# A change to a kernel

A Trainium2 kernel in raw Bass. Each change is traced through the code before it is run; then its result is given, and at the end why.

## The reference

~~~python
import numpy as np
import jax
import jax.numpy as jnp
def _softmax(x, axis=-1):
    return jax.nn.softmax(x, axis=axis)
def _gelu(x):
    return jax.nn.gelu(x, approximate=True)
def _silu(x):
    return jax.nn.silu(x)
def _sigmoid(x):
    return jax.nn.sigmoid(x)
def _layernorm(x, axis=-1, eps=1e-05):
    m = jnp.mean(x, axis=axis, keepdims=True)
    v = jnp.var(x, axis=axis, keepdims=True)
    return (x - m) / jnp.sqrt(v + eps)
def _scatter_add(tgt, idx, src, axis=0):
    return tgt.at[idx].add(src)
def _segment_sum(src, seg, n):
    return jax.ops.segment_sum(src, seg, n)
kernel_name = 'mk_adj_resnorm_d1_adj_r2_6f2131'
def setup_inputs(seed: int=0):
    np.random.seed(seed)
    _w = jnp.asarray
    def _rec_inputs():
        import jax
        import jax.numpy as jnp
        _gk = jax.random.key(seed)
        x = 0.5 + 0.2887 * jax.random.normal(jax.random.fold_in(_gk, 1), (4096, 256), jnp.float32)
        _a = jax.random.bernoulli(jax.random.fold_in(_gk, 2), 0.00195312, (4096, 4096))
        _a = jnp.logical_or(_a, jnp.eye(4096, dtype=bool))
        _af = _a.astype(jnp.float32)
        _af = _af * jax.random.uniform(jax.random.fold_in(_gk, 3), (4096, 4096), jnp.float32, 0.05, 1)
        adj = _af
        return (x, adj)
    x, adj = _rec_inputs()
    def _L0_gnn_setup():
        import jax, jax.numpy as jnp
        import numpy as np
        N = 4096
        IN_C = 256
        OUT_C = 256
        key = jax.random.key(seed)
        k1, k2, k3 = jax.random.split(key, 3)
        adj_matrix = jax.random.uniform(k1, (N, N), dtype=jnp.float32)
        x = jax.random.uniform(k2, (N, IN_C), dtype=jnp.float32)
        weight = jax.random.uniform(k3, (IN_C, OUT_C), dtype=jnp.float32) / 4 - 0.125
        return {'x': x, 'adj_matrix': adj_matrix, 'weight': weight}
    _L0_gnn_all = _L0_gnn_setup()
    _L0_gnn_in = {k: v for k, v in _L0_gnn_all.items() if k in ('weight',)}
    del _L0_gnn_all
    return {'x': x, 'adj': adj, 'L0_gnn_weight': _L0_gnn_in['weight']}
def reference(x, adj, L0_gnn_weight):
    import jax
    import jax.numpy as jnp
    def _L0_gnn_ref(x, adj_matrix, weight):
        import jax, jax.numpy as jnp
        import numpy as np
        N = 4096
        IN_C = 256
        OUT_C = 256
        n = adj_matrix.shape[0]
        deg = jnp.sum(adj_matrix, axis=1)
        dinv = (deg + 1.0) ** (-0.5)
        aug = dinv[:, None] * (adj_matrix + jnp.eye(n, dtype=adj_matrix.dtype)) * dinv[None, :]
        return jax.nn.relu(aug @ x @ weight)
    x = _layernorm(x + _L0_gnn_ref(x, adj, L0_gnn_weight), axis=-1)
    return x
_drawn_inputs = setup_inputs
def setup_inputs(seed=0):
    import zlib
    import numpy as np
    out = dict(_drawn_inputs(seed))
    spreads = {}
    factors = {}
    for name, (base, spread) in spreads.items():
        noise = np.random.default_rng([zlib.crc32(name.encode()), seed]).standard_normal(out[name].shape)
        drawn = base * np.exp(spread * noise) if base else spread * noise
        out[name] = jnp.asarray(drawn.astype(out[name].dtype))
    for name, factor in factors.items():
        out[name] = (out[name] * factor).astype(out[name].dtype)
    return out
~~~

## The kernel

This version passes the check below.

~~~python
import concourse.bass as bass
from concourse import mybir
from contextlib import ExitStack
P = 128
N = 4096
C = 256
CT = C // P
R = 512
T = R // P
B = N // R
BLK = T * R
HALF = BLK // 2
EPS = 1e-5
RAW_SLOTS = 4
SPLIT_SLOTS = 2
NAT_SLOTS = 2
XT_SLOTS = 2
X_SLOTS = 4
EARLY = 3
def tri(k):
    return k * (k + 1) // 2
PHASE1 = tri(B)
TOTAL = B * B
def upper(k):
    return sum(B - 1 - r for r in range(k))
def schedule():
    rows = [(k, tri(k), 0, k + 1) for k in range(B)]
    rows += [(k, PHASE1 + upper(k), k + 1, B - 1 - k) for k in range(B - 1)]
    return rows
def nat_turns(k):
    left, slots = B - 1 - k, k - 1
    turns = [left // slots + (i < left % slots) for i in range(slots)]
    return turns + [0] * (k + 1 - slots)
def build(nc, at, nat, xt, w, x, out):
    f32 = mybir.dt.float32
    f32r = mybir.dt.float32r
    ALU = mybir.AluOpType
    ACT = mybir.ActivationFunctionType
    AX = mybir.AxisListType
    ctx = ExitStack()
    with ctx:
        def sb(name, shape, dt=f32):
            return ctx.enter_context(nc.sbuf_tensor(name, shape, dt))
        def bank(name):
            return ctx.enter_context(nc.psum_tensor(name, [P, 512], f32))
        def sem(name):
            return ctx.enter_context(nc.semaphore(name))
        raw = sb("raw", [P, RAW_SLOTS * BLK + R])
        hi = sb("hi", [P, SPLIT_SLOTS * BLK], f32r)
        lo = sb("lo", [P, SPLIT_SLOTS * BLK], f32r)
        hi_f = hi[:, :].bitcast(f32)
        natx = sb("natx", [P, NAT_SLOTS * BLK])
        y = sb("y", [P, N // P, 2, C], f32r)
        y_f = y[:, :, :, :].bitcast(f32)
        xw = sb("xw", [P, N // P, C])
        colsum = sb("colsum", [P, BLK])
        folded = sb("folded", [P, R])
        xts = sb("xts", [P, XT_SLOTS, CT, R])
        ws = sb("ws", [P, CT, C])
        ones = sb("ones", [P, 1])
        ident = sb("ident", [P, P])
        natsum = sb("natsum", [P, B, T, B])
        natdeg = sb("natdeg", [P, T])
        deg = sb("deg", [P, T])
        root = sb("root", [P, T])
        inv = sb("inv", [P, T])
        tmp = sb("tmp", [P, T])
        dinv = sb("dinv", [P, N // P])
        stats = sb("stats", [P, T, 6])
        moments = sb("moments", [P, T, 2])
        var = sb("var", [P, T])
        rstd = sb("rstd", [P, T])
        zbanks = [[bank(f"z{s}{c}") for c in range(CT)] for s in range(2)]
        side = [bank(f"side{h}") for h in range(2)]
        deg_bank = bank("degsum")
        w_loaded = sem("w_loaded")
        xt_loaded = [sem(f"xt_loaded{s}") for s in range(XT_SLOTS)]
        raw_loaded = [sem(f"raw_loaded{s}") for s in range(RAW_SLOTS)]
        nat_loaded = [sem(f"nat_loaded{s}") for s in range(NAT_SLOTS)]
        x_loaded = [sem(f"x_loaded{s}") for s in range(X_SLOTS)]
        stored = [sem(f"stored{s}") for s in range(X_SLOTS)]
        raw_ready = sem("raw_ready")
        ident_zero = sem("ident_zero")
        ident_ready = sem("ident_ready")
        consts = sem("consts")
        xw_done = sem("xw_done")
        xw_copied = sem("xw_copied")
        diag_ready = sem("diag_ready")
        hi_ready = sem("hi_ready")
        lo_ready = sem("lo_ready")
        halves_used = sem("halves_used")
        summed = sem("summed")
        fold_done = sem("fold_done")
        nat_summed = sem("nat_summed")
        deg_summed = sem("deg_summed")
        var_ready = sem("var_ready")
        root_ready = sem("root_ready")
        dinv_ready = sem("dinv_ready")
        yhi_ready = sem("yhi_ready")
        y_ready = sem("y_ready")
        z_copied = sem("z_copied")
        z_added = sem("z_added")
        turned = sem("turned")
        relu_done = sem("relu_done")
        normed = sem("normed")
        step = sem("step")
        DIAG = [tri(k) + k for k in range(B)]
        ROWS = schedule()
        FINISH = [B - 1] + list(range(B - 1))
        LAST = [ROWS[B - 1 + e][1] + ROWS[B - 1 + e][3] - 1 for e in range(B)]
        SUMMED = [tri(k - 1) + max(j, 1) if k else 0 for k in range(B) for j in range(k + 1)]
        def raw_at(n, a=0, size=BLK):
            return raw[:, bass.ds((n % RAW_SLOTS) * BLK + a, size)]
        def split_at(tensor, n, a=0, size=BLK):
            return tensor[:, bass.ds((n % SPLIT_SLOTS) * BLK + a, size)]
        def zt(k):
            return xw[:, k * T:(k + 1) * T, :].rearrange("p t c -> p (t c)").rearrange(
                "p (c r) -> p c r", c=CT)
        def xslot(e):
            s = e % X_SLOTS
            return natx[:, s * T * C:(s + 1) * T * C].rearrange("p (t c) -> p t c", c=C)
        def relu_slot(e):
            return xts[:, e % XT_SLOTS, :, :].rearrange("p c r -> p (c r)").rearrange(
                "p (t c) -> p t c", c=C)
        def sweep(eng, start, stop, body):
            if stop - start >= 3:
                with eng.Fori(start, stop) as n:
                    body(n)
            else:
                for n in range(start, stop):
                    body(n)
        block = ctx.enter_context(nc.Block())
        @block.sync
        def _(sp):
            sp.dma_start(ws[:, :, :], w).then_inc(w_loaded, 16)
            def load_xt(b):
                if b >= XT_SLOTS:
                    sp.wait_ge(xw_done, 2 * (b - XT_SLOTS) + 2)
                sp.dma_start(xts[:, b % XT_SLOTS, :, :], xt[b]).then_inc(xt_loaded[b % XT_SLOTS], 16)
            def load_raw(n):
                if n >= RAW_SLOTS:
                    sp.wait_ge(lo_ready, 2 * (n - RAW_SLOTS) + 2)
                    if 1 <= n - RAW_SLOTS < tri(EARLY):
                        sp.wait_ge(summed, SUMMED[n - RAW_SLOTS])
                sp.dma_start(raw_at(n), at[n]).then_inc(raw_loaded[n % RAW_SLOTS], 16)
            def load_nat(m):
                if m >= NAT_SLOTS:
                    sp.wait_ge(nat_summed, m - NAT_SLOTS + 1)
                s = m % NAT_SLOTS
                sp.dma_start(natx[:, s * BLK:(s + 1) * BLK], nat[m]).then_inc(nat_loaded[s], 16)
            load_xt(0)
            load_xt(1)
            for k in range(B):
                if k < EARLY:
                    for j in range(k + 1):
                        load_raw(tri(k) + j)
                    for i in range(B - 1 - k):
                        load_nat(upper(k) + i)
                        if k == 0 and i + XT_SLOTS < B:
                            load_xt(i + XT_SLOTS)
                else:
                    m = upper(k)
                    for j, turns in enumerate(nat_turns(k)):
                        load_raw(tri(k) + j)
                        for _ in range(turns):
                            load_nat(m)
                            m += 1
            sp.wait_ge(nat_summed, upper(B))
            def load_x(e):
                if e >= X_SLOTS:
                    sp.wait_ge(stored[e % X_SLOTS], 16 * (e // X_SLOTS))
                sp.dma_start(xslot(e), x[FINISH[e]]).then_inc(x_loaded[e % X_SLOTS], 16)
            def store(e):
                sp.wait_ge(normed, T * (e + 1))
                sp.dma_start(out[FINISH[e]], xslot(e)).then_inc(stored[e % X_SLOTS], 16)
            for e in range(X_SLOTS):
                load_x(e)
            n = PHASE1
            for e in range(B):
                stop = min(TOTAL, LAST[e] + RAW_SLOTS + 5)
                for i in range(n, stop):
                    load_raw(i)
                n = max(n, stop)
                store(e)
                if e + X_SLOTS < B:
                    load_x(e + X_SLOTS)
            for s in range(X_SLOTS):
                sp.wait_ge(stored[s], 16 * len(range(s, B, X_SLOTS)))
        @block.gpsimd
        def _(pool):
            nc.gpsimd.memset(ident[:, :], 0.0).then_inc(ident_zero, 1)
            pool.wait_ge(ident_zero, 1)
            nc.gpsimd.affine_select(out=ident[:, :], in_=ident[:, :], compare_op=ALU.not_equal, fill=1.0,
                                    base=0, pattern=[[-1, P]], channel_multiplier=1).then_inc(ident_ready, 1)
            with pool.Fori(0, TOTAL // RAW_SLOTS) as i:
                for s in range(RAW_SLOTS):
                    pool.wait_ge(raw_loaded[s], 16 * (i + 1))
                    pool.sem_inc(raw_ready, 1)
        @block.scalar
        def _(act):
            def round_hi(n):
                act.wait_ge(raw_ready, n + 1)
                for h in range(2):
                    if not isinstance(n, int) or n >= SPLIT_SLOTS:
                        act.wait_ge(halves_used, 2 * (n - SPLIT_SLOTS) + h + 1)
                    nc.scalar.activation(split_at(hi, n, h * HALF, HALF), raw_at(n, h * HALF, HALF),
                                         ACT.Copy).then_inc(hi_ready, 1)
            def round_diag(k):
                act.wait_ge(diag_ready, k + 1)
                round_hi(DIAG[k])
            def sum_nat(k, i):
                m = upper(k) + i
                s = m % NAT_SLOTS
                act.wait_ge(nat_loaded[s], 16 * (m // NAT_SLOTS + 1))
                if m == 0:
                    act.wait_ge(consts, 1)
                for t in range(T):
                    a = natx[:, s * BLK + t * R:s * BLK + (t + 1) * R]
                    last = nc.scalar.activation(a, a, ACT.Copy, accum_out=natsum[:, k, t, i:i + 1])
                last.then_inc(nat_summed, 1)
            def copy_xw(b):
                for h in range(2):
                    act.wait_ge(xw_done, 2 * b + h + 1)
                    nc.scalar.activation(xw[:, b * T + 2 * h:b * T + 2 * h + 2, :], side[h][:, :],
                                         ACT.Copy).then_inc(xw_copied, 1)
            def take_root(i, src):
                act.wait_ge(var_ready, i + 1)
                nc.scalar.activation(root[:, :], src[:, :], ACT.Sqrt).then_inc(root_ready, 1)
            def hi_of_y(k):
                act.wait_ge(dinv_ready, k + 1)
                for t in range(k * T, (k + 1) * T):
                    nc.scalar.activation(y[:, t, 0, :], xw[:, t, :], ACT.Copy,
                                         scale=dinv[:, t:t + 1]).then_inc(yhi_ready, 1)
            def copy_z(k):
                act.wait_ge(halves_used, 2 * DIAG[k] + 2)
                act.wait_ge(y_ready, k + 1)
                for c in range(CT):
                    last = nc.scalar.activation(zt(k)[:, c, :], zbanks[k % 2][c][:, :], ACT.Copy)
                last.then_inc(z_copied, 1)
            def relu(e):
                k = FINISH[e]
                if e >= XT_SLOTS:
                    act.wait_ge(var_ready, B + e - XT_SLOTS + 1)
                for t in range(T):
                    act.wait_ge(turned, T * e + t // 2 * 2 + 2)
                    nc.scalar.activation(relu_slot(e)[:, t, :], side[t // 2][:, t % 2 * C:(t % 2 + 1) * C],
                                         ACT.Relu, scale=dinv[:, k * T + t:k * T + t + 1]).then_inc(relu_done, 1)
            for k in range(B):
                n0 = tri(k)
                if k == 0:
                    for i in range(B):
                        copy_xw(i)
                        if i < B - 1:
                            sum_nat(0, i)
                elif k < EARLY:
                    round_hi(n0)
                    copy_z(k - 1)
                    sweep(act, n0 + 1, n0 + k, round_hi)
                    for i in range(B - 1 - k):
                        sum_nat(k, i)
                else:
                    i = 0
                    for j, turns in enumerate(nat_turns(k)[:k]):
                        if turns or j < 2:
                            round_hi(n0 + j)
                            first = j + 1
                        if j == 1:
                            copy_z(k - 1)
                        for _ in range(turns):
                            sum_nat(k, i)
                            i += 1
                    sweep(act, n0 + first, n0 + k, round_hi)
                take_root(k, deg)
                hi_of_y(k)
                round_diag(k)
            n = PHASE1
            for e in range(B):
                stop = min(TOTAL, LAST[e] + 3)
                if e == 0:
                    round_hi(n)
                    copy_z(B - 1)
                    n += 1
                sweep(act, n, stop, round_hi)
                n = max(n, stop)
                relu(e)
                stop = min(TOTAL, LAST[e] + 4)
                sweep(act, n, stop, round_hi)
                n = max(n, stop)
                take_root(B + e, var)
        @block.vector
        def _(dve):
            chain = [0]
            def link(instruction):
                chain[0] += 1
                instruction.then_inc(step, 1)
                dve.wait_ge(step, chain[0])
            nc.vector.memset(ones[:, :], 1.0)
            nc.vector.memset(natsum[:, :, :, :], 0.0).then_inc(consts, 1)
            def add_identity(k):
                n = DIAG[k]
                dve.wait_ge(raw_ready, n + 1)
                if k == 0:
                    dve.wait_ge(ident_ready, 1)
                s = n % RAW_SLOTS * BLK
                a = raw[:, s:s + T * (R + P)].rearrange("p (u c) -> p u c", u=T)[:, :, 0:P]
                nc.vector.tensor_tensor(a, a, ident[:, :].unsqueeze(1).broadcast_to([P, T, P]),
                                        ALU.add).then_inc(diag_ready, 1)
                dve.wait_ge(diag_ready, k + 1)
            def sum_first(k):
                n0 = tri(k)
                if k == 1:
                    add_identity(k)
                dve.wait_ge(raw_ready, n0 + 2)
                nc.vector.tensor_tensor(colsum[:, :], raw_at(n0), raw_at(n0 + 1), ALU.add).then_inc(summed, 1)
            def sum_next(k):
                def body(n):
                    dve.wait_ge(raw_ready, n + 1)
                    dve.wait_ge(summed, n - k - 1)
                    nc.vector.tensor_tensor(colsum[:, :], colsum[:, :], raw_at(n), ALU.add).then_inc(summed, 1)
                return body
            def fold(k):
                src = raw_at(0) if k == 0 else colsum[:, :]
                if k:
                    dve.wait_ge(summed, tri(k))
                link(nc.vector.tensor_tensor(colsum[:, 0:HALF], src[:, 0:HALF], src[:, HALF:BLK], ALU.add))
                if k:
                    dve.wait_ge(deg_summed, k)
                nc.vector.tensor_tensor(folded[:, :], colsum[:, 0:R], colsum[:, R:2 * R],
                                        ALU.add).then_inc(fold_done, 1)
            def take_half(n, h):
                dve.wait_ge(hi_ready, 2 * n + h + 1)
                nc.vector.tensor_tensor(split_at(lo, n, h * HALF, HALF), raw_at(n, h * HALF, HALF),
                                        split_at(hi_f, n, h * HALF, HALF), ALU.subtract).then_inc(lo_ready, 1)
            def take_lo(n):
                take_half(n, 0)
                take_half(n, 1)
            def refine(d, result):
                link(nc.vector.reciprocal(inv[:, :], root[:, :]))
                link(nc.vector.scalar_tensor_tensor(out=tmp[:, :], in0=inv[:, :], scalar=-0.5, in1=inv[:, :],
                                                    op0=ALU.mult, op1=ALU.mult))
                link(nc.vector.tensor_tensor(tmp[:, :], tmp[:, :], d, ALU.mult))
                return nc.vector.scalar_tensor_tensor(out=result, in0=tmp[:, :], scalar=1.5, in1=inv[:, :],
                                                      op0=ALU.add, op1=ALU.mult)
            def scale_factors(k):
                dve.wait_ge(nat_summed, upper(k + 1))
                link(nc.vector.tensor_reduce(natdeg[:, :], natsum[:, k, :, :], AX.X, ALU.add))
                dve.wait_ge(deg_summed, k + 1)
                nc.vector.tensor_tensor(deg[:, :], deg_bank[:, 0:T], natdeg[:, :], ALU.add).then_inc(var_ready, 1)
                dve.wait_ge(root_ready, k + 1)
                dve.wait_ge(var_ready, k + 1)
                refine(deg[:, :], dinv[:, k * T:(k + 1) * T]).then_inc(dinv_ready, 1)
            def lo_of_y(k):
                dve.wait_ge(dinv_ready, k + 1)
                for t in range(k * T, (k + 1) * T):
                    dve.wait_ge(yhi_ready, t + 1)
                    last = nc.vector.scalar_tensor_tensor(out=y[:, t, 1, :], in0=xw[:, t, :],
                                                          scalar=dinv[:, t:t + 1], in1=y_f[:, t, 0, :],
                                                          op0=ALU.mult, op1=ALU.subtract)
                last.then_inc(y_ready, 1)
            def add_z(e):
                g = B - 1 + e
                a = zt(FINISH[e])
                dve.wait_ge(halves_used, 2 * LAST[e] + 2)
                dve.wait_ge(z_copied, FINISH[e] + 1)
                for c in range(CT):
                    last = nc.vector.tensor_tensor(a[:, c, :], a[:, c, :], zbanks[g % 2][c][:, :], ALU.add)
                last.then_inc(z_added, 1)
            def residual(e, tiles):
                xe = xslot(e)
                dve.wait_ge(x_loaded[e % X_SLOTS], 16 * (e // X_SLOTS + 1))
                for t in tiles:
                    dve.wait_ge(relu_done, T * e + t + 1)
                    link(nc.vector.tensor_tensor(xe[:, t, :], xe[:, t, :], relu_slot(e)[:, t, :], ALU.add))
                    link(nc.vector.bn_stats(stats[:, t, :], xe[:, t, :]))
                    last = nc.vector.bn_aggr(moments[:, t, :], stats[:, t, :])
                if T - 1 in tiles:
                    link(last)
                    nc.vector.tensor_scalar(var[:, :], moments[:, :, 1], EPS, None, ALU.add).then_inc(var_ready, 1)
            def normalise(e):
                xe = xslot(e)
                dve.wait_ge(root_ready, B + e + 1)
                dve.wait_ge(var_ready, B + e + 1)
                link(refine(var[:, :], rstd[:, :]))
                for t in range(T):
                    nc.vector.tensor_scalar(xe[:, t, :], xe[:, t, :], moments[:, t, 0:1], rstd[:, t:t + 1],
                                            ALU.subtract, ALU.mult).then_inc(normed, 1)
            for k in range(B):
                n0 = tri(k)
                if k == 0:
                    add_identity(0)
                    fold(0)
                elif k == 1:
                    take_lo(n0)
                    sum_first(1)
                    fold(1)
                elif k == 2:
                    take_lo(n0)
                    sum_first(2)
                    take_lo(n0 + 1)
                    add_identity(2)
                    sum_next(2)(n0 + 2)
                    fold(2)
                else:
                    sum_first(k)
                    take_lo(n0)
                    sum_next(k)(n0 + 2)
                    def middle(n, following=sum_next(k)):
                        take_lo(n)
                        following(n + 2)
                    sweep(dve, n0 + 1, n0 + k - 2, middle)
                    take_lo(n0 + k - 2)
                    add_identity(k)
                    sum_next(k)(n0 + k)
                    fold(k)
                    take_lo(n0 + k - 1)
                scale_factors(k)
                lo_of_y(k)
                take_lo(n0 + k)
            n = PHASE1
            for e in range(B):
                for after, attend in ((1, add_z), (2, lambda e: residual(e, (0, 1))),
                                      (3, lambda e: residual(e, (2, 3))), (4, normalise)):
                    if e == 0 and after == 1:
                        take_lo(n)
                        n += 1
                        continue
                    stop = min(TOTAL, LAST[e] + after + 1)
                    sweep(dve, n, stop, take_lo)
                    n = max(n, stop)
                    attend(e)
        @block.tensor
        def _(pe):
            def multiply_x(b):
                s = b % XT_SLOTS
                if b == 0:
                    pe.wait_ge(w_loaded, 16)
                pe.wait_ge(xt_loaded[s], 16 * (b // XT_SLOTS + 1))
                for h in range(2):
                    if b:
                        pe.wait_ge(xw_copied, 2 * (b - 1) + h + 1)
                    for q in range(2):
                        t = 2 * h + q
                        for c in range(CT):
                            last = nc.tensor.matmul(side[h][:, q * C:(q + 1) * C],
                                                    xts[:, s, c, t * P:(t + 1) * P], ws[:, c, :],
                                                    start=(c == 0), stop=(c == CT - 1))
                    last.then_inc(xw_done, 1)
            def sum_degrees(k):
                pe.wait_ge(fold_done, k + 1)
                if k == 0:
                    pe.wait_ge(consts, 1)
                else:
                    pe.wait_ge(var_ready, k)
                for t in range(T):
                    last = nc.tensor.matmul(deg_bank[:, t:t + 1], folded[:, t * P:(t + 1) * P], ones[:, :],
                                            start=True, stop=True)
                last.then_inc(deg_summed, 1)
            def multiply(g, n, j, first, last):
                z = zbanks[g % 2]
                if first and 2 <= g < B + 2:
                    pe.wait_ge(z_copied, g - 1)
                elif first and g >= B + 2:
                    pe.wait_ge(z_added, g - B - 1)
                pe.wait_ge(y_ready, j + 1)
                for h in range(2):
                    pe.wait_ge(lo_ready, 2 * n + h + 1)
                    for u in range(h * T // 2, (h + 1) * T // 2):
                        a = n % SPLIT_SLOTS * BLK + u * R
                        opens, closes = first and u == 0, last and u == T - 1
                        for c in range(CT):
                            y_hi = y[:, j * T + u, 0, c * P:(c + 1) * P]
                            y_lo = y[:, j * T + u, 1, c * P:(c + 1) * P]
                            nc.tensor.matmul(z[c][:, :], y_hi, hi[:, a:a + R], start=opens, stop=False)
                            nc.tensor.matmul(z[c][:, :], y_hi, lo[:, a:a + R], start=False, stop=False)
                            done = nc.tensor.matmul(z[c][:, :], y_lo, hi[:, a:a + R], start=False, stop=closes)
                    done.then_inc(halves_used, 1)
            def turn_back(e):
                k = FINISH[e]
                if e:
                    pe.wait_ge(z_added, e)
                    pe.wait_ge(relu_done, T * e)
                else:
                    pe.wait_ge(z_copied, B)
                    pe.wait_ge(xw_copied, 2 * B)
                for t in range(T):
                    for c in range(CT):
                        a = t % 2 * C + c * P
                        last = nc.tensor.transpose(side[t // 2][:, a:a + P], zt(k)[:, c, t * P:(t + 1) * P],
                                                   ident[:, :])
                    last.then_inc(turned, 1)
            for b in range(B):
                multiply_x(b)
            for g, (k, n0, j0, count) in enumerate(ROWS):
                for i in range(count):
                    if g < B and i == (k if k < EARLY else k - 1):
                        sum_degrees(k)
                    multiply(g, n0 + i, j0 + i, i == 0, i == count - 1)
                    for e in range(B):
                        if n0 + i == LAST[e] + 1:
                            turn_back(e)
            turn_back(B - 1)
def kernel(x, adj, L0_gnn_weight):
    import numpy as np
    import concourse.bacc as bacc
    from concourse.bass_utils import run_bass_kernel_spmd
    x, adj, weight = (np.asarray(a) for a in (x, adj, L0_gnn_weight))
    blocks = adj.reshape(B, T, P, B, T, P)
    lower = [(k, j) for k in range(B) for j in range(k + 1)]
    higher = [(k, j) for k in range(B) for j in range(k + 1, B)]
    at = np.stack([blocks[k, :, :, j].transpose(3, 2, 0, 1).reshape(P, BLK) for k, j in lower + higher])
    nat = np.stack([blocks[k, :, :, j].transpose(1, 0, 2, 3).reshape(P, BLK) for k, j in higher])
    xt = np.ascontiguousarray(x.reshape(B, R, 2, P).transpose(0, 3, 2, 1))
    xn = np.ascontiguousarray(x.reshape(B, T, P, C).transpose(0, 2, 1, 3))
    wn = np.ascontiguousarray(weight.reshape(2, P, C).transpose(1, 0, 2))
    nc = bacc.Bacc("TRN2", target_bir_lowering=False, num_devices=1)
    arrays = {"in_at": at, "in_nat": nat, "in_xt": xt, "in_w": wn, "in_x": xn}
    aps = [nc.dram_tensor(name, a.shape, mybir.dt.from_np(a.dtype), kind="ExternalInput").ap()
           for name, a in arrays.items()]
    aps.append(nc.dram_tensor("out", xn.shape, mybir.dt.float32, kind="ExternalOutput").ap())
    build(nc, *aps)
    r = run_bass_kernel_spmd(nc, [arrays], core_ids=[0])
    got = r.results[0]["out"]
    return np.ascontiguousarray(got.transpose(0, 2, 1, 3)).reshape(N, C)
~~~

## The check

Each version is built for the chip and then run in the instruction-level simulator with its race detector on. The run must end, and the outputs must be finite and agree with the reference within bounds. A version can fail by a data race, a semaphore race, a deadlock, NaN or inf, wrong values, a read of memory that it has not written, or a refusal by the build. The simulator fills memory that was never written with NaN and refuses most reads of bytes that still belong to an earlier tile.

## Change 1, to the kernel above

~~~diff
--- before.py
+++ after.py
@@ -17,15 +17,21 @@
 XT_SLOTS = 2
 X_SLOTS = 4
 EARLY = 3
-def tri(k):
-    return k * (k + 1) // 2
-PHASE1 = tri(B)
+def low(k):
+    return max(k + 1, 2)
+def start(k):
+    return sum(low(r) for r in range(k))
+def upper(k):
+    return sum(B - low(r) for r in range(k))
+PHASE1 = start(B)
 TOTAL = B * B
-def upper(k):
-    return sum(B - 1 - r for r in range(k))
+ORDER = [3, 6, 2, 5, 1, 4, 0]
 def schedule():
-    rows = [(k, tri(k), 0, k + 1) for k in range(B)]
-    rows += [(k, PHASE1 + upper(k), k + 1, B - 1 - k) for k in range(B - 1)]
+    rows = [(k, start(k), 0, low(k)) for k in range(B)]
+    n = PHASE1
+    for k in ORDER:
+        rows.append((k, n, low(k), B - low(k)))
+        n += B - low(k)
     return rows
 def nat_turns(k):
     left, slots = B - 1 - k, k - 1
@@ -104,11 +110,11 @@
         relu_done = sem("relu_done")
         normed = sem("normed")
         step = sem("step")
-        DIAG = [tri(k) + k for k in range(B)]
+        DIAG = [start(k) + k for k in range(B)]
         ROWS = schedule()
-        FINISH = [B - 1] + list(range(B - 1))
+        FINISH = [B - 1] + ORDER
         LAST = [ROWS[B - 1 + e][1] + ROWS[B - 1 + e][3] - 1 for e in range(B)]
-        SUMMED = [tri(k - 1) + max(j, 1) if k else 0 for k in range(B) for j in range(k + 1)]
+        SUMMED = [start(k) - k + max(j, 1) for k in range(B) for j in range(low(k))]
         def raw_at(n, a=0, size=BLK):
             return raw[:, bass.ds((n % RAW_SLOTS) * BLK + a, size)]
         def split_at(tensor, n, a=0, size=BLK):
@@ -140,7 +146,7 @@
             def load_raw(n):
                 if n >= RAW_SLOTS:
                     sp.wait_ge(lo_ready, 2 * (n - RAW_SLOTS) + 2)
-                    if 1 <= n - RAW_SLOTS < tri(EARLY):
+                    if n - RAW_SLOTS < start(EARLY):
                         sp.wait_ge(summed, SUMMED[n - RAW_SLOTS])
                 sp.dma_start(raw_at(n), at[n]).then_inc(raw_loaded[n % RAW_SLOTS], 16)
             def load_nat(m):
@@ -152,16 +158,16 @@
             load_xt(1)
             for k in range(B):
                 if k < EARLY:
-                    for j in range(k + 1):
-                        load_raw(tri(k) + j)
-                    for i in range(B - 1 - k):
+                    for j in range(low(k)):
+                        load_raw(start(k) + j)
+                    for i in range(B - low(k)):
+                        if k == 0:
+                            load_xt(i + XT_SLOTS)
                         load_nat(upper(k) + i)
-                        if k == 0 and i + XT_SLOTS < B:
-                            load_xt(i + XT_SLOTS)
                 else:
                     m = upper(k)
                     for j, turns in enumerate(nat_turns(k)):
-                        load_raw(tri(k) + j)
+                        load_raw(start(k) + j)
                         for _ in range(turns):
                             load_nat(m)
                             m += 1
@@ -246,18 +252,20 @@
                     nc.scalar.activation(relu_slot(e)[:, t, :], side[t // 2][:, t % 2 * C:(t % 2 + 1) * C],
                                          ACT.Relu, scale=dinv[:, k * T + t:k * T + t + 1]).then_inc(relu_done, 1)
             for k in range(B):
-                n0 = tri(k)
+                n0 = start(k)
                 if k == 0:
-                    for i in range(B):
-                        copy_xw(i)
-                        if i < B - 1:
-                            sum_nat(0, i)
+                    copy_xw(0)
+                    copy_xw(1)
+                    for i in range(B - low(0)):
+                        sum_nat(0, i)
+                        copy_xw(i + 2)
                 elif k < EARLY:
                     round_hi(n0)
-                    copy_z(k - 1)
-                    sweep(act, n0 + 1, n0 + k, round_hi)
-                    for i in range(B - 1 - k):
+                    for i in range(B - low(k)):
                         sum_nat(k, i)
+                        if k == 2 and i == 1:
+                            round_hi(n0 + 1)
+                            copy_z(0)
                 else:
                     i = 0
                     for j, turns in enumerate(nat_turns(k)[:k]):
@@ -265,7 +273,9 @@
                             round_hi(n0 + j)
                             first = j + 1
                         if j == 1:
-                            copy_z(k - 1)
+                            copy_z(k - 2 if k == EARLY else k - 1)
+                            if k == EARLY:
+                                copy_z(k - 1)
                         for _ in range(turns):
                             sum_nat(k, i)
                             i += 1
@@ -273,6 +283,8 @@
                 take_root(k, deg)
                 hi_of_y(k)
                 round_diag(k)
+                if k == 0:
+                    round_hi(1)
             n = PHASE1
             for e in range(B):
                 stop = min(TOTAL, LAST[e] + 3)
@@ -307,8 +319,8 @@
                                         ALU.add).then_inc(diag_ready, 1)
                 dve.wait_ge(diag_ready, k + 1)
             def sum_first(k):
-                n0 = tri(k)
-                if k == 1:
+                n0 = start(k)
+                if k < 2:
                     add_identity(k)
                 dve.wait_ge(raw_ready, n0 + 2)
                 nc.vector.tensor_tensor(colsum[:, :], raw_at(n0), raw_at(n0 + 1), ALU.add).then_inc(summed, 1)
@@ -319,10 +331,8 @@
                     nc.vector.tensor_tensor(colsum[:, :], colsum[:, :], raw_at(n), ALU.add).then_inc(summed, 1)
                 return body
             def fold(k):
-                src = raw_at(0) if k == 0 else colsum[:, :]
-                if k:
-                    dve.wait_ge(summed, tri(k))
-                link(nc.vector.tensor_tensor(colsum[:, 0:HALF], src[:, 0:HALF], src[:, HALF:BLK], ALU.add))
+                dve.wait_ge(summed, SUMMED[start(k + 1) - 1])
+                link(nc.vector.tensor_tensor(colsum[:, 0:HALF], colsum[:, 0:HALF], colsum[:, HALF:BLK], ALU.add))
                 if k:
                     dve.wait_ge(deg_summed, k)
                 nc.vector.tensor_tensor(folded[:, :], colsum[:, 0:R], colsum[:, R:2 * R],
@@ -370,11 +380,15 @@
                 dve.wait_ge(x_loaded[e % X_SLOTS], 16 * (e // X_SLOTS + 1))
                 for t in tiles:
                     dve.wait_ge(relu_done, T * e + t + 1)
-                    link(nc.vector.tensor_tensor(xe[:, t, :], xe[:, t, :], relu_slot(e)[:, t, :], ALU.add))
-                    link(nc.vector.bn_stats(stats[:, t, :], xe[:, t, :]))
+                    last = nc.vector.tensor_tensor(xe[:, t, :], xe[:, t, :], relu_slot(e)[:, t, :], ALU.add)
+                link(last)
+                for t in tiles:
+                    last = nc.vector.bn_stats(stats[:, t, :], xe[:, t, :])
+                link(last)
+                for t in tiles:
                     last = nc.vector.bn_aggr(moments[:, t, :], stats[:, t, :])
+                link(last)
                 if T - 1 in tiles:
-                    link(last)
                     nc.vector.tensor_scalar(var[:, :], moments[:, :, 1], EPS, None, ALU.add).then_inc(var_ready, 1)
             def normalise(e):
                 xe = xslot(e)
@@ -385,14 +399,12 @@
                     nc.vector.tensor_scalar(xe[:, t, :], xe[:, t, :], moments[:, t, 0:1], rstd[:, t:t + 1],
                                             ALU.subtract, ALU.mult).then_inc(normed, 1)
             for k in range(B):
-                n0 = tri(k)
-                if k == 0:
-                    add_identity(0)
-                    fold(0)
-                elif k == 1:
-                    take_lo(n0)
-                    sum_first(1)
-                    fold(1)
+                n0 = start(k)
+                if k < 2:
+                    if k:
+                        take_lo(n0)
+                    sum_first(k)
+                    fold(k)
                 elif k == 2:
                     take_lo(n0)
                     sum_first(2)
@@ -416,6 +428,8 @@
                 scale_factors(k)
                 lo_of_y(k)
                 take_lo(n0 + k)
+                if k == 0:
+                    take_lo(1)
             n = PHASE1
             for e in range(B):
                 for after, attend in ((1, add_z), (2, lambda e: residual(e, (0, 1))),
@@ -492,7 +506,9 @@
                 multiply_x(b)
             for g, (k, n0, j0, count) in enumerate(ROWS):
                 for i in range(count):
-                    if g < B and i == (k if k < EARLY else k - 1):
+                    if g == 0:
+                        sum_degrees(i)
+                    elif 2 <= g < B and i == (k if k < EARLY else k - 1):
                         sum_degrees(k)
                     multiply(g, n0 + i, j0 + i, i == 0, i == count - 1)
                     for e in range(B):
@@ -505,10 +521,10 @@
     from concourse.bass_utils import run_bass_kernel_spmd
     x, adj, weight = (np.asarray(a) for a in (x, adj, L0_gnn_weight))
     blocks = adj.reshape(B, T, P, B, T, P)
-    lower = [(k, j) for k in range(B) for j in range(k + 1)]
-    higher = [(k, j) for k in range(B) for j in range(k + 1, B)]
-    at = np.stack([blocks[k, :, :, j].transpose(3, 2, 0, 1).reshape(P, BLK) for k, j in lower + higher])
-    nat = np.stack([blocks[k, :, :, j].transpose(1, 0, 2, 3).reshape(P, BLK) for k, j in higher])
+    stream = [(k, j0 + i) for k, _, j0, count in schedule() for i in range(count)]
+    summed_only = [(k, j) for k in range(B) for j in range(low(k), B)]
+    at = np.stack([blocks[k, :, :, j].transpose(3, 2, 0, 1).reshape(P, BLK) for k, j in stream])
+    nat = np.stack([blocks[k, :, :, j].transpose(1, 0, 2, 3).reshape(P, BLK) for k, j in summed_only])
     xt = np.ascontiguousarray(x.reshape(B, R, 2, P).transpose(0, 3, 2, 1))
     xn = np.ascontiguousarray(x.reshape(B, T, P, C).transpose(0, 2, 1, 3))
     wn = np.ascontiguousarray(weight.reshape(2, P, C).transpose(1, 0, 2))
~~~

### Trace

1. Hunks in order.
- `low`, `start`, `upper`, `PHASE1`, `ORDER`, `schedule`: new block numbering; the phase-2 rows are permuted.
- `DIAG`, `FINISH`, `LAST`, `SUMMED`: constants used by waits on `halves_used`, `z_copied` and `summed`.
- SP: `load_raw` guard, loop bounds, and `load_xt` placed before `load_nat`.
- ACT: `copy_xw`/`sum_nat` order at k=0, `copy_z(0)` moved to k=2, `copy_z(1)` moved to k=3, extra `round_hi(1)`.
- DVE: `sum_first` and `fold` for k=0, `residual` split into three passes, extra `take_lo(1)`.
- PE: `sum_degrees(0)` and `sum_degrees(1)` inside row 0.
- Host: `at` and `nat` stacked by the new order.

2. Numbers. `low` = 2,2,3,4,5,6,7,8. `start` = 0,2,4,7,11,16,22,29, so `PHASE1` = 37. `upper` = 0,6,12,17,21,24,26,27,27, and 37+27 = 64 = `TOTAL`. `DIAG` = 0,3,6,10,15,21,28,36. The phase-2 rows are k=3: 37-40, k=6: 41, k=2: 42-46, k=5: 47-48, k=1: 49-54, k=4: 55-57, k=0: 58-63. `LAST` = 36,40,41,46,48,54,57,63. The host's `stream` follows `schedule()`, so `at[n]` matches, and `summed_only` has 27 blocks in the order of `upper(k)+i`.

3. Does `SUMMED` agree with the increments? Row k makes low(k)-1 adds, cumulatively 1,2,4,7,...,29. `SUMMED` gives [1,1],[2,2],[3,3,4],[5,5,6,7]; at index 36 it is 29-7+7 = 29. In `sum_next(2)` at n=6 the wait is 6-2-1 = 3, which is the count after `sum_first(2)`. At k=3, n=9 it is 5, again the prior count. These agree.

4. Does the start-up cycle resolve? DVE does `add_identity(0)`, `sum_first(0)`, `fold(0)`, then waits `nat_summed`>=6. ACT runs six `sum_nat(0,i)` and copies xw 0..7. SP's `load_xt(i+2)` waits only on `xw_done`, which PE's `multiply_x` drives. `sum_degrees(0)` follows `fold_done`>=1. Then y(0), `round_hi(0)`, `round_hi(1)`, `take_lo(0)`, `take_lo(1)`. Nothing here waits on its own successor.

5. Row 1: PE multiplies n=0, giving `halves_used`=2, then `sum_degrees(1)` waits `fold_done`>=2 and `var_ready`>=1. ACT `round_hi(2)` needs `halves_used`>=2, which is met. DVE does `take_lo(2)`, `add_identity(1)`, `sum_first(1)`, `fold(1)` with `deg_summed`>=1, so `folded` is free. y(1) follows, then PE's n=1, and `round_hi(3)` needs `halves_used`>=4. This closes. `raw` 2 and 3 load without slot waits, and `load_raw(4)` needs `lo_ready`>=2 and `summed`>=1.

6. Is `copy_z(0)` too early? It waits `halves_used`>=2*0+2 = 2, though row 0 now ends at n=1 and needs 4. On the same ACT queue `round_hi(5)` comes before it and has waited for 2*(5-2)+2 = 8, so both blocks are complete. `copy_z(1)` waits for 8, and row 1 ends at n=3. PE's g=2 waits `z_copied`>=1 and g=3 waits >=2. At k=3 `round_hi(8)` needs n=6 only, so `copy_z(1)` and `copy_z(2)` come before PE needs them. Ordered and live.

7. `residual` passes: each pass ends with `link(last)` on the in-order DVE, and the last pass links before `var` reads `moments`. The earlier tile's `tensor_tensor` is ahead of the linked one in that queue. No fault found there.

8. Phase 2 has LAST[1]=40 and LAST[2]=41, adjacent. Do ACT and DVE still interleave consistently? ACT: e=0 covers `round_hi` 37..38, `relu(0)`, 39, `take_root(8)`. For e=1, stop=43, so 40..42, then `relu(1)`, then stop=44 gives 43, then `take_root(9)`. For e=2, stop=41+3=44, so nothing; then `relu(2)`; only afterwards does stop=45 give `round_hi(44)`.

9. DVE: e=0 takes 37, 38, residual, 39, residual, 40, `normalise(0)`. For e=1: stop 42 gives `take_lo(41)`, `add_z(1)`; stop 43 gives 42 and residual; stop 44 gives 43 and residual; stop 40+4+1 = 45 gives `take_lo(44)`, and after it `normalise(1)`. For e=2: stop 43 adds nothing, then `add_z(2)`.

10. PE: after n=41 it runs `turn_back(1)`, which waits `z_added`>=1, met by `add_z(1)`. Then n=42 (g=10, `z_added`>=1), then `turn_back(2)`, since 42 == LAST[2]+1, with `pe.wait_ge(z_added, 2)`.

11. Follow the waits. `take_lo(44)` waits `hi_ready`>=2*44+1 = 89. Blocks 0..43 give only 88, and the 89th increment comes from `round_hi(44)`. That stands behind `relu(2)` on ACT, whose t=0 waits `turned`>=4*2+0+2 = 10. Two `turn_back` calls give 8; the rest come from `turn_back(2)`, which waits `z_added`>=2. The second `z_added` increment is `add_z(2)`, which follows `take_lo(44)` and `normalise(1)` on DVE. So DVE waits for ACT, ACT for PE, and PE for DVE.

12. Could another increment break it? `hi_ready` is raised only in `round_hi`, `z_added` only in `add_z`, and `add_z(0)` is skipped by `continue`, so the count at that point is 1. `turned` comes only from `turn_back`. SP does not matter: with stop = 36+9 = 45 it has loaded raw 44 before `store(0)`. The cycle holds on every schedule.

13. Was the old spacing safe? DVE's last take before `normalise(e)` is LAST[e]+4. ACT for e+1 rounds up to LAST[e+1]+2 before `relu(e+1)`, so a gap of at least 2 is needed. Old `LAST` was 35,42,48,53,57,60,62,63; its one gap of 1 is at the end, clipped by `TOTAL`. The new gap 40 to 41 is mid-stream and is not clipped. Even the gap 46 to 48 would suffice; only e=1 to e=2 fails.

14. Weighing. Phase 1 traces cleanly, with `copy_z(0)` the riskiest wait there, closed by `round_hi(5)`. No race was found ahead of the stop. The three-way cycle among `take_lo(44)`, `relu(2)` and `turn_back(2)` is certain, so the forecast is that the run will stop with engines waiting on each other.

Verdict before the run: it deadlocks (chance of passing: 3 in 100).

### Result

The version deadlocked.

~~~text
DeadlockException: Deadlock detected!
simulate(): machine quiescent with 11 timeline(s) still parked — deadlock:
  Core 0: DVE waits for ACT, ACT waits for PE, PE waits for DVE.
  The program has branches, so an instruction said to be still to come may never run.
  Core 0: DVE is stuck at I-1851 (TensorTensor, kernel.py:342): hi_ready (Sem124) is 88 and must be >= 89. ACT I-947 (Activation, kernel.py:212) would add 1, but comes 5 instructions after I-938, where ACT is stuck; 21 more instructions would add to it.
  Core 0: ACT is stuck at I-938 (Activation, kernel.py:252): turned (Sem138) is 8 and must be >= 10. PE I-3569 (Matmult, kernel.py:502) would add 1, but comes 2 instructions after I-3567, where PE is stuck; 23 more instructions would add to it.
  Core 0: PE is stuck at I-3567 (EventSemaphore, just before kernel.py:502): z_added (Sem137) is 1 and must be >= 2. DVE I-1871 (TensorTensor, kernel.py:376) would add 1, but comes 13 instructions after I-1851, where DVE is stuck; 5 more instructions would 
~~~

## Trying a fix

Step 11 found it. DVE's `hi_ready` 88 of 89 is `take_lo(44)`, ACT's `turned` 8 of 10 is `relu(2)`, PE's `z_added` 1 of 2 is `turn_back(2)`. ACT must round what `normalise(e - 1)` precedes before `relu(e)`; `ORDER` can stay.

~~~diff
--- before.py
+++ after.py
@@ -288,5 +288,5 @@
             n = PHASE1
             for e in range(B):
-                stop = min(TOTAL, LAST[e] + 3)
+                stop = min(TOTAL, max(LAST[e] + 3, LAST[e - 1] + 5 if e else 0))
                 if e == 0:
                     round_hi(n)
~~~

For e=2 the stop becomes 45, so `round_hi(44)` precedes `relu(2)`. It needs block 42 multiplied, which PE does before `turn_back(2)`; `take_root(9)` is already queued ahead. Other rows keep their stops. SP has raw 44 loaded before `store(0)`, and later loads wait only for takes that precede the matching `normalise`. The remaining risk is a fault in the unrun tail, which the recount did not show. Chance of passing: 90 in 100.

The patched version passed the check.

The run confirms the cure: the swapped ACT order ends the deadlock, and nothing hidden behind it showed; the patched version was not run on a chip. The cause's "what `normalise(e - 1)` precedes" is backwards: ACT must round the blocks taken before `normalise(e - 1)`. `ORDER` stays whole. Given up is only `relu(2)`'s freedom to start before `round_hi(44)`. The printed `LAST` shows no other place to mend.

## Why change 1 failed

The rule comes from the code: no engine's queue may hold an increment behind a wait that depends on it. Here each engine handles the rows' finishing work in a fixed order, so the spacing of `LAST` decides whether the queues agree.

Before the change the same loops were protected by that spacing. The gaps in `LAST` were at least 2, except 62 to 63, where `TOTAL` clips the takes.

A chip would hang too (not run): the Trainium skill's page on debugging hangs names an unsatisfiable set of semaphore waits as a cause.

The trace in hindsight. The trace's forecast was right, and step 11 decided it, resting on the queue orders in steps 8 to 10. Step 13's gap rule recounts: the last take is at `LAST[e]+4`, ACT reaches `LAST[e+1]+2`, so a gap of 2 suffices. The patched version raises that second bound where the gap is smaller and leaves the row order alone.

Step 7 gives only part of its ground, the queue order: the VectorE page says the pipeline flush is no data-visibility fence. The same page reports that one intervening DVE op removed the stale read, and here the second tile's linked op stands between the first tile's op and its reader. The patched version keeps those grouped links, and its pass in the simulator does not settle the chip. The failing run had already reached the phase-2 tail, so no deadlock arose earlier, as steps 4 to 6 held.

To carry over. When a reordering changes the spacing of rows whose finishing work is staggered over several engines, recompute every gap. For the smallest unclipped gap, write out each engine's queue and check that no increment stands behind a wait that depends on it.
